# A change to a kernel

A Trainium2 kernel in raw Bass. Each change is traced through the code before it is run; then its result is given, and at the end why.

## The inputs

From the reference program:

~~~python
kernel_name = 'mk_cond_resid_d2_seqx_r8_14b6c7'
~~~

The reference program's inputs, by name, type and shape:

~~~text
x: float32 [64, 32, 512]
itok_B_6_15: int32 [64]
itok_B_3_7: int32 [64]
L0_cond_base_weight: float32 [512, 512]
L0_cond_base_bias: float32 [512]
L0_cond_lora_A_w: float32 [32, 16, 512]
L0_cond_lora_B_w: float32 [32, 512, 16]
L1_cond_A: float32 [8, 512, 16]
L1_cond_B: float32 [8, 16, 512]
~~~

## The kernel

This version passes the check below.

~~~python
from contextlib import ExitStack
import concourse.bass as bass
from concourse import mybir
F32 = mybir.dt.float32
F32R = mybir.dt.float32r
I32 = mybir.dt.int32
U32 = mybir.dt.uint32
ALU = mybir.AluOpType
ACT = mybir.ActivationFunctionType
P = 128
B, S, D = 64, 32, 512
R = 16
N0, N1 = 32, 8
C = D // P
NB = P // S
NBLK = B * S // P
PAIRS = NBLK // 2
WARM_UPS = 11
L0, L1 = 0, 1
HI, LO = 0, 1
GROUPS = (N0 + N1) * R // P
G_COL, BB_COL = D, D + P
ROW = BB_COL + 4
def two_lora_layers(nc, x, ids0, ids1, weight, bias, lora_a, lora_b, l1_a, l1_b, out):
    x_blocks = x.rearrange("(k a) s d -> k (a s) d", a=NB)
    out_blocks = out.rearrange("(k a) s d -> k (a s) d", a=NB)
    ctx = ExitStack()
    with ctx:
        def sb(name, shape, dtype=F32):
            return ctx.enter_context(nc.sbuf_tensor(name, shape, dtype))
        def sem(name):
            return ctx.enter_context(nc.semaphore(name))
        ids = sb("ids", [1, NBLK, 2, NB], I32)
        w_rows = sb("w_rows", [P, C, D])
        a_rows = sb("a_rows", [P, C, D])
        bw_rows = sb("bw_rows", [P, P, R])
        a1_rows = sb("a1_rows", [N1 * C, P, R])
        b1_rows = sb("b1_rows", [P, D])
        bias_all = sb("bias_all", [P, D])
        x_in = sb("x_in", [P, 2, D])
        ident = sb("ident", [P, P])
        batch_mask = sb("batch_mask", [P, NB, S])
        wd = sb("wd", [P, 2, C, P + D + P], F32R)
        table0_rounded = sb("table0_rounded", [P, N0, 2, C, R], F32R)
        table1_rounded = sb("table1_rounded", [P, N1, 2, C, R], F32R)
        bw_cols = sb("bw_cols", [P, C, N0 * R])
        b1_cols = sb("b1_cols", [P, C, P])
        bw_by_rank = sb("bw_by_rank", [P, R, P])
        a1_by_rank = sb("a1_by_rank", [N1 * C, R, P])
        row_ends = sb("row_ends", [P, GROUPS, ROW - D])
        ids_all = sb("ids_all", [P, 2, NBLK, NB], I32)
        ids_all_f = sb("ids_all_f", [P, 2, NBLK, NB])
        rank_mask = sb("rank_mask", [P, 2, NB])
        row_of_rank = sb("row_of_rank", [P, 2, NB], I32)
        row_of_rank_f = sb("row_of_rank_f", [P, 2, NB])
        row_terms = sb("row_terms", [P, NBLK, 2, NB])
        row_sums = sb("row_sums", [P, NBLK])
        rows = sb("rows", [P, NBLK], U32)
        rows_now = [sb("rows_now_even", [P, 1], U32), sb("rows_now_odd", [P, 1], U32)]
        bias_b1_terms = sb("bias_b1_terms", [P, D])
        gathered_rows = sb("gathered_rows", [P, 2, ROW])
        xt = sb("xt", [P, 2, C, 2, P], F32R)
        up_rows = sb("up_rows", [P, 2, 2, D], F32R)
        bb_sel = sb("bb_sel", [P, 2, 1])
        g_sel = sb("g_sel", [P, 2, NB, 2, R])
        u_blocks = sb("u_blocks", [P, P])
        u_own = sb("u_own", [P, P])
        u_sel = sb("u_sel", [P, 2, P], F32R)
        warm = sb("warm", [P, P])
        y = sb("y", [P, 2, D])
        psum = ctx.enter_context(nc.psum_tensor("psum", [P, 8, D], F32))
        banks = [psum[:, i, :] for i in range(8)]
        U, EDGE_U, XT = 4, 5, 7
        HALF = D // 2
        W_LEFT, D_AT, U_AT = (0, P), (P + D, 0), ((1, HALF), (0, 0))
        def products(slot):
            return psum[:, 2 * slot:2 * slot + 2, W_LEFT[slot]:W_LEFT[slot] + HALF]
        def u_of(slot):
            at_bank, left = U_AT[slot]
            return psum[:, 2 * slot + at_bank, left:left + P]
        by_rank_dram = nc.dram_tensor("by_rank", (GROUPS * P, ROW), F32, kind="Internal").ap()
        ids_in, a_in, bw_in = sem("ids_in"), sem("a_in"), sem("bw_in")
        w_in = [sem("w_in_first"), sem("w_in_second")]
        a1_in, b1_in, bias_all_in = sem("a1_in"), sem("b1_in"), sem("bias_all_in")
        ids_all_in, table_stored = sem("ids_all_in"), sem("table_stored")
        x_loaded = [sem("x_loaded_even"), sem("x_loaded_odd")]
        gathered = [sem("gathered_even"), sem("gathered_odd")]
        y_stored = [sem("y_stored_even"), sem("y_stored_odd")]
        pool_step, zeros_ready = sem("pool_step"), sem("zeros_ready")
        ident_ready, masks_ready = sem("ident_ready"), sem("masks_ready")
        act_by_rank_ready, dve_by_rank_ready = sem("act_by_rank_ready"), sem("dve_by_rank_ready")
        rows_step, rows_ready, warm_ready = sem("rows_step"), sem("rows_ready"), sem("warm_ready")
        filled = sem("filled")
        act_drained = sem("act_drained")
        dve_drained = sem("dve_drained")
        w_plus = sem("w_plus")
        bias_b1_step, bias_b1_ready = sem("bias_b1_step"), sem("bias_b1_ready")
        xt_filled, u_filled, gh_filled, out_filled = sem("xt_filled"), sem("u_filled"), sem("gh_filled"), sem("out_filled")
        xt_hi_ready, xt_lo_ready = sem("xt_hi_ready"), sem("xt_lo_ready")
        sel0_ready, sel1_ready = sem("sel0_ready"), sem("sel1_ready")
        up_hi_ready, up_ready = sem("up_hi_ready"), sem("up_ready")
        g_ready = sem("g_ready")
        u_blocks_ready, u_own_ready = sem("u_blocks_ready"), sem("u_own_ready")
        u_hi_ready, u_ready = sem("u_hi_ready"), sem("u_ready")
        rows_now_ready, gather_issued = sem("rows_now_ready"), sem("gather_issued")
        y_ready = sem("y_ready")
        FILL_BANKS = 7
        BW_FILL, B1_FILL, W_FILL, G_FILL, A_FILL, C1_FILL, FILLS = 0, 4, (5, 6, 8, 9), 7, 10, (14, 15), 16
        BY_ACT = [f for f in range(FILLS) if f not in (BW_FILL, BW_FILL + 2, B1_FILL, G_FILL)]
        BY_DVE = [f for f in range(FILLS) if f not in (BW_FILL + 1, BW_FILL + 3)]
        def bank(f):
            return banks[(f + EDGE_U - C1_FILL[0]) % FILL_BANKS]
        def wait_drained(engine, f):
            engine.wait_ge(act_drained, sum(g <= f for g in BY_ACT))
            engine.wait_ge(dve_drained, sum(g <= f for g in BY_DVE))
        block = ctx.enter_context(nc.Block())
        @block.sync
        def _(sp):
            w_view = weight.rearrange("(c p) d -> p c d", p=P)
            half = D // 2
            sp.dma_start(bw_rows[:, :, :], lora_b.rearrange("n (c p) r -> (n c) p r", p=P)).then_inc(bw_in, 16)
            sp.dma_start(b1_rows[:, :], l1_b.rearrange("n r d -> (n r) d")).then_inc(b1_in, 16)
            sp.dma_start(w_rows[:, :, 0:half], w_view[:, :, 0:half]).then_inc(w_in[0], 16)
            sp.dma_start(a1_rows[:, :, :], l1_a.rearrange("n (c p) r -> (n c) p r", p=P)).then_inc(a1_in, 16)
            sp.dma_start(w_rows[:, :, half:D], w_view[:, :, half:D]).then_inc(w_in[1], 16)
            sp.dma_start(bias_all[:, :], bias.rearrange("(a n) -> a n", a=1).to_broadcast([P, D])).then_inc(bias_all_in, 16)
            for layer, ids_of in ((L0, ids0), (L1, ids1)):
                sp.dma_start(ids_all[:, layer, :, :].rearrange("p k b -> p (k b)"),
                             ids_of.rearrange("(a k) -> a k", a=1).to_broadcast([P, B])).then_inc(ids_all_in, 16)
            sp.dma_start(x_in[:, 0, :], x_blocks[0, :, :]).then_inc(x_loaded[0], 16)
            sp.dma_start(a_rows[:, :, :], lora_a.rearrange("(g n) r d -> (n r) g d", g=C)).then_inc(a_in, 16)
            for layer, ids_of in ((L0, ids0), (L1, ids1)):
                sp.dma_start(ids[0:1, :, layer, :],
                             ids_of.rearrange("(a k b) -> a k b", a=1, b=NB)).then_inc(ids_in, 16)
            for n, by_rank_part, row in ((N0, bw_by_rank, 0), (N1, a1_by_rank, N0 * R)):
                done = 1 if n == N0 else 2
                sp.wait_ge(act_by_rank_ready, done)
                sp.wait_ge(dve_by_rank_ready, done)
                for c in range(C):
                    view = by_rank_dram[row:row + n * R, c * P:(c + 1) * P].rearrange("(n r) o -> n r o", r=R)
                    sp.dma_start(view, by_rank_part[bass.ds(c, n, step=C), :, :]).then_inc(table_stored, 16)
            sp.wait_ge(zeros_ready, 2)
            sp.wait_ge(bias_b1_ready, 1)
            wait_drained(sp, G_FILL)
            sp.dma_start(by_rank_dram.rearrange("(g p) c -> p g c", p=P)[:, :, D:ROW], row_ends[:, :, :]).then_inc(table_stored, 16)
            sp.dma_start(x_in[:, 1, :], x_blocks[1, :, :]).then_inc(x_loaded[1], 16)
            def load(k, slot):
                sp.wait_ge(xt_filled, k - 1)
                sp.dma_start(x_in[:, slot, :], x_blocks[k, :, :]).then_inc(x_loaded[slot], 16)
            def store(k, slot):
                sp.wait_ge(y_ready, k + 1)
                sp.dma_start(out_blocks[k, :, :], y[:, slot, :]).then_inc(y_stored[slot], 16)
            load(2, 0)
            with sp.Fori(0, PAIRS - 2) as i:
                load(i * 2 + 3, 1)
                store(i * 2, 0)
                load(i * 2 + 4, 0)
                store(i * 2 + 1, 1)
            load(NBLK - 1, 1)
            for k in range(NBLK - 4, NBLK - 1):
                store(k, k % 2)
            for half in range(2):
                cols = slice(half * HALF, (half + 1) * HALF)
                sp.wait_ge(y_ready, NBLK + half)
                sp.dma_start(out_blocks[NBLK - 1, :, cols], y[:, 1, cols]).then_inc(y_stored[1], 16)
            sp.wait_ge(y_stored[0], 16 * (NBLK // 2))
            sp.wait_ge(y_stored[1], 16 * (NBLK // 2 + 1))
        @block.gpsimd
        def _(pool):
            nc.gpsimd.memset(ident[:, :], 0.0).then_inc(pool_step, 1)
            nc.gpsimd.memset(g_sel[:, :, :, :, :], 0.0).then_inc(pool_step, 1)
            nc.gpsimd.memset(rank_mask[:, :, :], 1.0).then_inc(pool_step, 1)
            nc.gpsimd.memset(batch_mask[:, :, :], 1.0).then_inc(pool_step, 1)
            pool.wait_ge(pool_step, 4)
            nc.gpsimd.affine_select(out=ident[:, :], in_=ident[:, :], compare_op=ALU.not_equal, fill=1.0,
                                    base=0, pattern=[[-1, P]], channel_multiplier=1).then_inc(ident_ready, 1)
            nc.gpsimd.iota(row_of_rank[:, :, :], pattern=[[(N0 - 1) * R, 2], [-2 * R, NB]], base=0,
                           channel_multiplier=1).then_inc(pool_step, 1)
            bands = ((rank_mask[:, :, :], [[-R, 2], [-2 * R, NB]], [[R, 2], [2 * R, NB]], R),
                     (batch_mask[:, :, :], [[-S, NB], [0, S]], [[S, NB], [0, S]], S))
            for band, below, above, height in bands:
                nc.gpsimd.affine_select(out=band, in_=band, compare_op=ALU.is_ge, fill=0.0, base=0,
                                        pattern=below, channel_multiplier=1).then_inc(pool_step, 1)
            pool.wait_ge(pool_step, 7)
            for band, below, above, height in bands:
                nc.gpsimd.affine_select(out=band, in_=band, compare_op=ALU.is_ge, fill=0.0, base=height - 1,
                                        pattern=above, channel_multiplier=-1).then_inc(masks_ready, 1)
            for s in range(2):
                nc.gpsimd.affine_select(out=g_sel[:, s, :, :, :], in_=g_sel[:, s, :, :, :],
                                        compare_op=ALU.not_equal, fill=1.0, base=0, pattern=[[-1, P]],
                                        channel_multiplier=1).then_inc(masks_ready, 1)
            nc.gpsimd.memset(row_ends[:, :, BB_COL - D:ROW - D], 0.0).then_inc(zeros_ready, 1)
            nc.gpsimd.memset(row_ends[:, GROUPS - 1, 0:P], 0.0).then_inc(zeros_ready, 1)
            def gather(k, slot, free=True):
                if free:
                    pool.wait_ge(g_ready, k - 1)
                    pool.wait_ge(up_ready, k - 1)
                nc.gpsimd.tensor_copy(rows_now[slot][:, :], rows[:, bass.ds(k, 1)]).then_inc(rows_now_ready, 1)
                pool.wait_ge(rows_now_ready, k + 1)
                pool.sem_inc(gather_issued, 1)
                nc.gpsimd.indirect_dma_start(out=gathered_rows[:, slot, :], out_offset=None, in_=by_rank_dram[:, :],
                                             in_offset=bass.IndirectOffsetOnAxis(ap=rows_now[slot][:, :], axis=0),
                                             ).then_inc(gathered[slot], 16)
            def up_low(k, slot):
                pool.wait_ge(up_hi_ready, k + 1)
                nc.gpsimd.tensor_tensor(out=up_rows[:, slot, LO, :], in0=gathered_rows[:, slot, 0:D],
                                        in1=up_rows[:, slot, HI, :], op=ALU.subtract).then_inc(up_ready, 1)
            def step(k, slot):
                up_low(k, slot)
                gather(k + 2, slot)
            pool.wait_ge(ident_ready, 1)
            for half in range(2):
                pool.wait_ge(w_in[half], 16)
                for oc in range(half * C // 2, (half + 1) * C // 2):
                    diagonal = w_rows[:, oc, oc * P:(oc + 1) * P]
                    nc.gpsimd.tensor_tensor(out=diagonal, in0=diagonal, in1=ident[:, :],
                                            op=ALU.add).then_inc(w_plus, 1)
            pool.wait_ge(bias_all_in, 16)
            pool.wait_ge(b1_in, 16)
            nc.gpsimd.tensor_tensor(out=bias_b1_terms[:, :], in0=b1_rows[:, :], in1=bias_all[:, :],
                                    op=ALU.mult).then_inc(bias_b1_step, 1)
            pool.wait_ge(ids_all_in, 32)
            nc.gpsimd.tensor_scalar(out=ids_all_f[:, :, :, :], in0=ids_all[:, :, :, :], scalar1=float(R), scalar2=None,
                                    op0=ALU.mult).then_inc(rows_step, 1)
            pool.wait_ge(masks_ready, 1)
            nc.gpsimd.tensor_copy(row_of_rank_f[:, :, :], row_of_rank[:, :, :]).then_inc(rows_step, 1)
            pool.wait_ge(rows_step, 2)
            for layer in (L0, L1):
                nc.gpsimd.tensor_tensor(
                    out=row_terms[:, :, layer, :], in0=ids_all_f[:, layer, :, :],
                    in1=row_of_rank_f[:, layer, :].unsqueeze(1).to_broadcast([P, NBLK, NB]),
                    op=ALU.add).then_inc(rows_step, 1)
            pool.wait_ge(rows_step, 4)
            for layer in (L0, L1):
                nc.gpsimd.tensor_tensor(
                    out=row_terms[:, :, layer, :], in0=row_terms[:, :, layer, :],
                    in1=rank_mask[:, layer, :].unsqueeze(1).to_broadcast([P, NBLK, NB]),
                    op=ALU.mult).then_inc(rows_step, 1)
            pool.wait_ge(rows_step, 6)
            nc.gpsimd.tensor_tensor(out=row_terms[:, :, L0, :], in0=row_terms[:, :, L0, :],
                                    in1=row_terms[:, :, L1, :], op=ALU.add).then_inc(rows_step, 1)
            pool.wait_ge(rows_step, 7)
            nc.gpsimd.tensor_tensor(out=row_terms[:, :, L0, 0:2], in0=row_terms[:, :, L0, 0:2],
                                    in1=row_terms[:, :, L0, 2:4], op=ALU.add).then_inc(rows_step, 1)
            pool.wait_ge(rows_step, 8)
            nc.gpsimd.tensor_tensor(out=row_sums[:, :].unsqueeze(2), in0=row_terms[:, :, L0, 0:1],
                                    in1=row_terms[:, :, L0, 1:2], op=ALU.add).then_inc(rows_step, 1)
            pool.wait_ge(rows_step, 9)
            nc.gpsimd.tensor_copy(rows[:, :], row_sums[:, :]).then_inc(rows_ready, 1)
            pool.wait_ge(rows_ready, 1)
            pool.wait_ge(table_stored, (2 * C + 1) * 16)
            gather(0, 0, free=False)
            gather(1, 1, free=False)
            step(0, 0)
            with pool.Fori(0, PAIRS - 2) as i:
                step(i * 2 + 1, 1)
                step(i * 2 + 2, 0)
            step(NBLK - 3, 1)
            up_low(NBLK - 2, 0)
            up_low(NBLK - 1, 1)
        def adapters_of(engine, k, layer):
            _, values = nc.values_load_multi_w_load_instructions(
                ids[0:1, bass.ds(k, 1), layer, :], engines=[engine.engine], min_val=0,
                max_val=(N0, N1)[layer] - 1,
                skip_runtime_bounds_check_because="the inputs index the adapter tables")
            return values
        @block.tensor
        def _(pe):
            def fill_room(f):
                if f >= FILL_BANKS:
                    wait_drained(pe, f - FILL_BANKS)
            pe.wait_ge(warm_ready, 1)
            for _ in range(WARM_UPS):
                nc.tensor.matmul(banks[XT][:, 0:P], warm[:, :], warm[:, :], start=True, stop=True)
            pe.wait_ge(ident_ready, 1)
            pe.wait_ge(bw_in, 16)
            for q in range(4):
                for r in range(4):
                    last = nc.tensor.transpose(bank(BW_FILL + q)[:, r * P:(r + 1) * P], bw_rows[:, :, 4 * q + r],
                                               ident[:, :])
                last.then_inc(filled, 1)
            pe.wait_ge(b1_in, 16)
            for c in range(C):
                last = nc.tensor.transpose(bank(B1_FILL)[:, c * P:(c + 1) * P], b1_rows[:, c * P:(c + 1) * P],
                                           ident[:, :])
            last.then_inc(filled, 1)
            def w_fills(chunks):
                for c in chunks:
                    fill_room(W_FILL[c])
                    if c % 2 == 0:
                        pe.wait_ge(w_in[c // 2], 16)
                        pe.wait_ge(w_plus, c + 2)
                    for oc in range(C):
                        last = nc.tensor.transpose(bank(W_FILL[c])[:, oc * P:(oc + 1) * P],
                                                   w_rows[:, oc, c * P:(c + 1) * P], ident[:, :])
                    last.then_inc(filled, 1)
            w_fills(range(C // 2))
            wait_drained(pe, B1_FILL)
            for g in range(4):
                for oc in range(C):
                    last = nc.tensor.matmul(bank(G_FILL)[:, g * P:(g + 1) * P], bw_cols[:, oc, g * P:(g + 1) * P],
                                            b1_cols[:, oc, :], start=(oc == 0), stop=(oc == C - 1))
            last.then_inc(filled, 1)
            w_fills(range(C // 2, C))
            def transpose_x(pair, slot):
                pe.wait_ge(x_loaded[slot], pair * 16 + 16)
                for c in range(C):
                    last = nc.tensor.transpose(banks[XT][:, c * P:(c + 1) * P], x_in[:, slot, c * P:(c + 1) * P],
                                               ident[:, :])
                last.then_inc(xt_filled, 1)
            transpose_x(0, 0)
            pe.wait_ge(a_in, 16)
            for g in range(4):
                fill_room(A_FILL + g)
                for c in range(C):
                    last = nc.tensor.transpose(bank(A_FILL + g)[:, c * P:(c + 1) * P],
                                               a_rows[:, g, c * P:(c + 1) * P], ident[:, :])
                last.then_inc(filled, 1)
            for h in range(2):
                fill_room(C1_FILL[h])
                for c in range(C // 2):
                    cols = slice((h * C // 2 + c) * P, (h * C // 2 + c + 1) * P)
                    for oc in range(C):
                        last = nc.tensor.matmul(bank(C1_FILL[h])[:, c * P:(c + 1) * P], w_rows[:, oc, cols],
                                                b1_cols[:, oc, :], start=(oc == 0), stop=(oc == C - 1))
                last.then_inc(filled, 1)
            HALVES = ((HI, HI), (HI, LO), (LO, HI))
            def base(k, slot, chunks, with_d=True, halves=range(2)):
                left = W_LEFT[slot]
                regions = [(left, left + HALF, P), (left, left + HALF, P + HALF)]
                if with_d:
                    at_bank, at = U_AT[slot]
                    start = min(at, left)
                    regions[at_bank] = (start, start + HALF + P, min(D_AT[slot], P + at_bank * HALF))
                for c in chunks:
                    for n, (x_part, w_part) in enumerate(HALVES):
                        for half in halves:
                            start, end, col = regions[half]
                            last = nc.tensor.matmul(psum[:, 2 * slot + half, start:end], xt[:, slot, c, x_part, :],
                                                    wd[:, w_part, c, col:col + end - start],
                                                    start=(c == 0 and n == 0), stop=(c == C - 1 and n == 2))
                if with_d and C - 1 in chunks and U_AT[slot][0] in halves:
                    last.then_inc(u_filled, 1)
            def edge_d(slot):
                for c in range(C):
                    for n, (x_part, d_part) in enumerate(HALVES):
                        last = nc.tensor.matmul(banks[EDGE_U][:, 0:P], xt[:, slot, c, x_part, :],
                                                wd[:, d_part, c, D_AT[slot]:D_AT[slot] + P],
                                                start=(c == 0 and n == 0), stop=(c == C - 1 and n == 2))
                last.then_inc(u_filled, 1)
            def wait_x(k):
                pe.wait_ge(xt_hi_ready, k + 1)
                pe.wait_ge(xt_lo_ready, k + 1)
            def wait_d(k):
                pe.wait_ge(sel0_ready, k + 1)
                pe.wait_ge(sel1_ready, k + 1)
            def add_gh(k, slot):
                pe.wait_ge(u_own_ready, k + 1)
                pe.wait_ge(g_ready, k + 1)
                nc.tensor.matmul(banks[U][:, 0:P], g_sel[:, slot, :, :, :], u_own[:, :],
                                 start=True, stop=True).then_inc(gh_filled, 1)
            def up(k, slot, by_half=False):
                pe.wait_ge(up_ready, k + 1)
                pe.wait_ge(u_ready, k + 1)
                for half in range(2):
                    for u_part, r_part in HALVES:
                        last = nc.tensor.matmul(products(slot)[:, half, :], u_sel[:, u_part, :],
                                                up_rows[:, slot, r_part, half * HALF:(half + 1) * HALF],
                                                start=False, stop=True, skip_group_check=True)
                    if half == 1 or by_half:
                        last.then_inc(out_filled, 1)
            def step(pair, slot, y_free=True):
                k = pair * 2 + slot
                wait_x(k)
                transpose_x(pair + slot, 1 - slot)
                wait_d(k)
                if y_free:
                    pe.wait_ge(y_ready, k - 1)
                base(k, slot, [0])
                add_gh(k - 1, 1 - slot)
                base(k, slot, range(1, C - 1))
                up(k - 1, 1 - slot)
                base(k, slot, [C - 1])
            wait_drained(pe, A_FILL + 1)
            wait_x(0)
            transpose_x(0, 1)
            base(0, 0, range(C), with_d=False)
            wait_d(0)
            edge_d(0)
            pe.wait_ge(masks_ready, 4)
            step(0, 1, y_free=False)
            with pe.Fori(1, PAIRS - 1) as i:
                step(i, 0)
                step(i, 1)
            step(PAIRS - 1, 0)
            wait_x(NBLK - 1)
            wait_d(NBLK - 1)
            pe.wait_ge(y_ready, NBLK - 2)
            d_half, other_half = U_AT[1][0], 1 - U_AT[1][0]
            base(NBLK - 1, 1, range(0, C // 2), halves=[d_half])
            add_gh(NBLK - 2, 0)
            base(NBLK - 1, 1, range(C // 2, C), halves=[d_half])
            base(NBLK - 1, 1, [0], halves=[other_half])
            up(NBLK - 2, 0)
            add_gh(NBLK - 1, 1)
            base(NBLK - 1, 1, range(1, C), halves=[other_half])
            up(NBLK - 1, 1, by_half=True)
        def by_adapter(fill, n):
            return bank(fill)[:, :].rearrange("p (c n r) -> p n c r", c=C, n=n)
        def by_rank(fill, n):
            return bank(fill)[:, :].rearrange("p (r n c) -> p c n r", n=n, c=C)
        def ranks_of_bw(q):
            return bw_cols[:, :, :].rearrange("p c (n r) -> p c n r", r=R)[:, :, :, 4 * q:4 * q + 4]
        def c1_by_adapter(h):
            return bank(C1_FILL[h])[:, 0:D // 2].rearrange("p (c n r) -> p n c r", c=C // 2, r=R)
        def selected(slot, b, layer):
            col = D_AT[slot] + (b * 2 + layer) * R
            return wd[:, :, :, col:col + R]
        @block.scalar
        def _(act):
            def copy(dst, src):
                return nc.scalar.activation(dst, src, ACT.Copy)
            for q in (1, 3):
                act.wait_ge(filled, BW_FILL + q + 1)
                copy(ranks_of_bw(q), by_rank(BW_FILL + q, N0)).then_inc(act_drained, 1)
            act.wait_ge(bw_in, 16)
            copy(bw_by_rank[:, 0:R // 2, :], bw_rows[:, :, 0:R // 2].rearrange("p o r -> p r o")).then_inc(act_by_rank_ready, 1)
            def w_high(chunks):
                for c in chunks:
                    act.wait_ge(filled, W_FILL[c] + 1)
                    copy(wd[:, HI, c, P:P + D], bank(W_FILL[c])[:, :]).then_inc(act_drained, 1)
            w_high(range(C // 2))
            act.wait_ge(a1_in, 16)
            copy(a1_by_rank[:, 0:R // 2, :], a1_rows[:, :, 0:R // 2].rearrange("p o r -> p r o")).then_inc(act_by_rank_ready, 1)
            w_high(range(C // 2, C))
            def xt_high(k, slot, free=True):
                act.wait_ge(xt_filled, k + 1)
                if free:
                    act.wait_ge(u_filled, k - 1)
                copy(xt[:, slot, :, HI, :], banks[XT].rearrange("p (c m) -> p c m", c=C)).then_inc(xt_hi_ready, 1)
            def select(k, slot, n0, free=True):
                if free:
                    act.wait_ge(u_filled, k - 1)
                for b in range(NB):
                    last = copy(selected(slot, b, L0), table0_rounded[:, bass.ds(n0[b], 1), :, :, :])
                last.then_inc(sel0_ready, 1)
            def up_high(k, slot, pair, free=True):
                act.wait_ge(gathered[slot], pair * 16 + 16)
                if free:
                    act.wait_ge(u_filled, k)
                copy(up_rows[:, slot, HI, :], gathered_rows[:, slot, 0:D]).then_inc(up_hi_ready, 1)
            def u_high(k):
                act.wait_ge(gh_filled, k + 1)
                copy(u_sel[:, HI, :], banks[U][:, 0:P]).then_inc(u_hi_ready, 1)
            def step(k, slot, pair):
                up_high(k, slot, pair)
                xt_high(k + 1, 1 - slot)
                u_high(k - 1)
                select(k + 1, 1 - slot, adapters_of(act, k + 1, L0))
            act.wait_ge(ids_in, 32)
            xt_high(0, 0, free=False)
            for g in range(4):
                act.wait_ge(filled, A_FILL + g + 1)
                copy(table0_rounded[:, g * 8:g * 8 + 8, 0, :, :], by_adapter(A_FILL + g, 8)).then_inc(act_drained, 1)
            first_n0 = [adapters_of(act, s, L0) for s in range(2)]
            for h in range(2):
                act.wait_ge(filled, C1_FILL[h] + 1)
                chunks = slice(h * C // 2, (h + 1) * C // 2)
                copy(table1_rounded[:, :, 0, chunks, :], c1_by_adapter(h)).then_inc(act_drained, 1)
            wait_drained(act, A_FILL + 3)
            select(0, 0, first_n0[0], free=False)
            xt_high(1, 1, free=False)
            select(1, 1, first_n0[1], free=False)
            up_high(0, 0, 0, free=False)
            with act.Fori(0, PAIRS - 1) as i:
                step(i * 2 + 1, 1, i)
                step(i * 2 + 2, 0, i + 1)
            up_high(NBLK - 1, 1, PAIRS - 1)
            u_high(NBLK - 2)
            u_high(NBLK - 1)
        @block.vector
        def _(dve):
            nc.vector.memset(warm[:, :], 0.0).then_inc(warm_ready, 1)
            def low(dst, whole, high):
                return nc.vector.tensor_tensor(out=dst, in0=whole, in1=high, op=ALU.subtract)
            for q in (0, 2):
                dve.wait_ge(filled, BW_FILL + q + 1)
                nc.vector.tensor_copy(ranks_of_bw(q), by_rank(BW_FILL + q, N0)).then_inc(dve_drained, 1)
            dve.wait_ge(filled, B1_FILL + 1)
            nc.vector.tensor_copy(b1_cols[:, :, :],
                                  bank(B1_FILL)[:, :].rearrange("p (c m) -> p c m", c=C)).then_inc(dve_drained, 1)
            dve.wait_ge(bw_in, 16)
            nc.vector.tensor_copy(bw_by_rank[:, R // 2:R, :],
                                  bw_rows[:, :, R // 2:R].rearrange("p o r -> p r o")).then_inc(dve_by_rank_ready, 1)
            def w_low(chunks):
                for c in chunks:
                    dve.wait_ge(act_drained, sum(g <= W_FILL[c] for g in BY_ACT))
                    low(wd[:, LO, c, P:P + D], bank(W_FILL[c])[:, :], wd[:, HI, c, P:P + D]).then_inc(dve_drained, 1)
            w_low(range(C // 2))
            dve.wait_ge(a1_in, 16)
            nc.vector.tensor_copy(a1_by_rank[:, R // 2:R, :],
                                  a1_rows[:, :, R // 2:R].rearrange("p o r -> p r o")).then_inc(dve_by_rank_ready, 1)
            dve.wait_ge(bias_b1_step, 1)
            dve.wait_ge(zeros_ready, 2)
            nc.vector.reduce_sum(row_ends[:, GROUPS - 1, BB_COL - D:BB_COL - D + 1], bias_b1_terms[:, :],
                                 axis=mybir.AxisListType.X).then_inc(bias_b1_ready, 1)
            dve.wait_ge(filled, G_FILL + 1)
            nc.vector.tensor_copy(row_ends[:, 0:N0 * R // P, 0:P],
                                  bank(G_FILL)[:, :].rearrange("p (g m) -> p g m", m=P)).then_inc(dve_drained, 1)
            w_low(range(C // 2, C))
            def xt_low(k, slot):
                dve.wait_ge(xt_hi_ready, k + 1)
                low(xt[:, slot, :, LO, :], banks[XT].rearrange("p (c m) -> p c m", c=C),
                    xt[:, slot, :, HI, :]).then_inc(xt_lo_ready, 1)
            def select(k, slot, n1, free=True):
                if free:
                    dve.wait_ge(u_filled, k - 1)
                for b in range(NB):
                    last = nc.vector.tensor_copy(selected(slot, b, L1), table1_rounded[:, bass.ds(n1[b], 1), :, :, :])
                last.then_inc(sel1_ready, 1)
            def select_g(slot, n1, pair):
                dve.wait_ge(gathered[slot], pair * 16 + 16)
                nc.vector.tensor_copy(bb_sel[:, slot, :], gathered_rows[:, slot, BB_COL:BB_COL + 1])
                for b in range(NB):
                    ranks = slice(2 * R * b, 2 * R * b + R)
                    last = nc.vector.tensor_copy(g_sel[ranks, slot, b, L1, :],
                                                 gathered_rows[ranks, slot, bass.ds(n1[b] * R + G_COL, R)])
                last.then_inc(g_ready, 1)
            def transpose_u(k, slot, source):
                dve.wait_ge(u_filled, k + 1)
                nc.vector.transpose(out=u_blocks[:, :], in_=source).then_inc(u_blocks_ready, 1)
                dve.wait_ge(u_blocks_ready, k + 1)
                dve.wait_ge(g_ready, k + 1)
                nc.vector.scalar_tensor_tensor(out=u_own[:, :], in0=u_blocks[:, :], scalar=bb_sel[:, slot, :],
                                               in1=batch_mask[:, :, :].rearrange("p b s -> p (b s)"),
                                               op0=ALU.add, op1=ALU.mult).then_inc(u_own_ready, 1)
            def u_split(k):
                dve.wait_ge(u_hi_ready, k + 1)
                low(u_sel[:, LO, :], banks[U][:, 0:P], u_sel[:, HI, :]).then_inc(u_ready, 1)
            def finish(k, pair, slot, stored=True):
                dve.wait_ge(out_filled, k + 1)
                if stored:
                    dve.wait_ge(y_stored[slot], pair * 16)
                nc.vector.tensor_tensor(out=y[:, slot, :].rearrange("p (h n) -> p h n", h=2), in0=products(slot),
                                        in1=bias_all[:, :].rearrange("p (h n) -> p h n", h=2),
                                        op=ALU.add).then_inc(y_ready, 1)
            def step(k, slot, last_pair, next_pair, stored=True, deferred_g=None, first=False):
                transpose_u(k - 1, 1 - slot, banks[EDGE_U][:, 0:P] if first else u_of(1 - slot))
                xt_low(k + 1, 1 - slot)
                n1 = adapters_of(dve, k + 1, L1)
                next_g = (1 - slot, n1, next_pair)
                u_split(k - 1)
                if deferred_g is not None:
                    select_g(*deferred_g)
                select(k + 1, 1 - slot, n1)
                if not first:
                    select_g(*next_g)
                finish(k - 1, last_pair, 1 - slot, stored)
                return next_g
            xt_low(0, 0)
            for g in range(4):
                dve.wait_ge(act_drained, sum(h <= A_FILL + g for h in BY_ACT))
                low(table0_rounded[:, g * 8:g * 8 + 8, 1, :, :], by_adapter(A_FILL + g, 8),
                    table0_rounded[:, g * 8:g * 8 + 8, 0, :, :]).then_inc(dve_drained, 1)
            dve.wait_ge(ids_in, 32)
            first_n1 = [adapters_of(dve, s, L1) for s in range(2)]
            for h in range(2):
                chunks = slice(h * C // 2, (h + 1) * C // 2)
                dve.wait_ge(act_drained, sum(g <= C1_FILL[h] for g in BY_ACT))
                low(table1_rounded[:, :, 1, chunks, :], c1_by_adapter(h),
                    table1_rounded[:, :, 0, chunks, :]).then_inc(dve_drained, 1)
            wait_drained(dve, C1_FILL[1])
            select(0, 0, first_n1[0], free=False)
            xt_low(1, 1)
            select(1, 1, first_n1[1], free=False)
            select_g(0, first_n1[0], 0)
            dve.wait_ge(bias_all_in, 16)
            third_g = step(1, 1, 0, 1, stored=False, deferred_g=(1, first_n1[1], 0), first=True)
            step(2, 0, 0, 1, stored=False, deferred_g=third_g)
            with dve.Fori(1, PAIRS - 1) as i:
                step(i * 2 + 1, 1, i, i + 1)
                step(i * 2 + 2, 0, i, i + 1)
            transpose_u(NBLK - 2, 0, u_of(0))
            u_split(NBLK - 2)
            dve.wait_ge(gh_filled, NBLK - 1)
            transpose_u(NBLK - 1, 1, u_of(1))
            finish(NBLK - 2, PAIRS - 1, 0)
            u_split(NBLK - 1)
            dve.wait_ge(y_stored[1], (PAIRS - 1) * 16)
            for half in range(2):
                cols = slice(half * HALF, (half + 1) * HALF)
                dve.wait_ge(out_filled, NBLK + half)
                nc.vector.tensor_tensor(out=y[:, 1, cols], in0=products(1)[:, half, :], in1=bias_all[:, cols],
                                        op=ALU.add).then_inc(y_ready, 1)
_INPUTS = ["x", "itok_B_6_15", "itok_B_3_7", "L0_cond_base_weight", "L0_cond_base_bias",
           "L0_cond_lora_A_w", "L0_cond_lora_B_w", "L1_cond_A", "L1_cond_B"]
def kernel(**inputs):
    import numpy as np
    import concourse.bacc as bacc
    from concourse.bass_utils import run_bass_kernel_spmd
    nc = bacc.Bacc("TRN2", target_bir_lowering=False, num_devices=1)
    arrays, args = {}, []
    for name in _INPUTS:
        a = np.ascontiguousarray(inputs[name])
        arrays[f"in_{name}"] = a
        args.append(nc.dram_tensor(f"in_{name}", a.shape, mybir.dt.from_np(a.dtype), kind="ExternalInput").ap())
    out = nc.dram_tensor("out", (B, S, D), F32, kind="ExternalOutput").ap()
    two_lora_layers(nc, *args, out)
    return run_bass_kernel_spmd(nc, [arrays], core_ids=[0]).results[0]["out"]
~~~

## The check

Each version is built for the chip and then run in the instruction-level simulator with its race detector on. The run must end, and the outputs must be finite and agree with the reference within bounds. A version can fail by a data race, a semaphore race, a deadlock, NaN or inf, wrong values, a read of memory that it has not written, or a refusal by the build. The simulator fills memory that was never written with NaN and refuses most reads of bytes that still belong to an earlier tile. The race detector takes semaphore waits and drains, with what follows from them, as order. Queue order serves between TensorE's matmuls and transposes, except in the row-tile case below; on another engine it does not order a compute instruction's write after an earlier compute instruction's read, whatever the distance. It also counts as data races, when nothing orders them, two engines on one PSUM bank and 32-partition quadrant, reads included; two matmuls from different row tiles of one tiling mode into one bank and quadrant; and two Pool instructions in which different Q7 cores both read or both write the same 16 partitions, the cores being counted from each operand's start partition. A wait on an engine's compute instruction covers its earlier compute instructions. Most reads of SBUF or PSUM bytes last written under another tensor's name are refused, padding included.

## Change 1, to the kernel above

~~~diff
--- before.py
+++ after.py
@@ -22,7 +22,7 @@
 G_COL, BB_COL = D, D + P
 ROW = BB_COL + 4
 def two_lora_layers(nc, x, ids0, ids1, weight, bias, lora_a, lora_b, l1_a, l1_b, out):
-    x_blocks = x.rearrange("(k a) s d -> k (a s) d", a=NB)
+    x_squares_of = x.rearrange("(k b) s (g e) -> k g s b e", b=NB, g=P // S)
     out_blocks = out.rearrange("(k a) s d -> k (a s) d", a=NB)
     ctx = ExitStack()
     with ctx:
@@ -37,7 +37,7 @@
         a1_rows = sb("a1_rows", [N1 * C, P, R])
         b1_rows = sb("b1_rows", [P, D])
         bias_all = sb("bias_all", [P, D])
-        x_in = sb("x_in", [P, 2, D])
+        x_squares = sb("x_squares", [P, 2, NB, P])
         ident = sb("ident", [P, P])
         batch_mask = sb("batch_mask", [P, NB, S])
         wd = sb("wd", [P, 2, C, P + D + P], F32R)
@@ -63,14 +63,14 @@
         up_rows = sb("up_rows", [P, 2, 2, D], F32R)
         bb_sel = sb("bb_sel", [P, 2, 1])
         g_sel = sb("g_sel", [P, 2, NB, 2, R])
-        u_blocks = sb("u_blocks", [P, P])
         u_own = sb("u_own", [P, P])
         u_sel = sb("u_sel", [P, 2, P], F32R)
         warm = sb("warm", [P, P])
         y = sb("y", [P, 2, D])
         psum = ctx.enter_context(nc.psum_tensor("psum", [P, 8, D], F32))
         banks = [psum[:, i, :] for i in range(8)]
-        U, EDGE_U, XT = 4, 5, 7
+        U, EDGE_U, U_BLOCKS, XT = 4, 5, 6, 7
+        u_blocks = banks[U_BLOCKS][:, 0:P]
         HALF = D // 2
         W_LEFT, D_AT, U_AT = (0, P), (P + D, 0), ((1, HALF), (0, 0))
         def products(slot):
@@ -110,12 +110,18 @@
         BY_DVE = [f for f in range(FILLS) if f not in (BW_FILL + 1, BW_FILL + 3)]
         def bank(f):
             return banks[(f + EDGE_U - C1_FILL[0]) % FILL_BANKS]
+        def chunk(rows_of, c):
+            return rows_of.rearrange("p (g c i) -> p c g i", g=P // S, c=C)[:, c, :, :]
         def wait_drained(engine, f):
             engine.wait_ge(act_drained, sum(g <= f for g in BY_ACT))
             engine.wait_ge(dve_drained, sum(g <= f for g in BY_DVE))
         block = ctx.enter_context(nc.Block())
         @block.sync
         def _(sp):
+            def load_squares(k, slot):
+                for g in range(P // S):
+                    sp.dma_start(x_squares[g * S:(g + 1) * S, slot, :, :],
+                                 x_squares_of[k, g, :, :, :]).then_inc(x_loaded[slot], 16)
             w_view = weight.rearrange("(c p) d -> p c d", p=P)
             half = D // 2
             sp.dma_start(bw_rows[:, :, :], lora_b.rearrange("n (c p) r -> (n c) p r", p=P)).then_inc(bw_in, 16)
@@ -127,7 +133,7 @@
             for layer, ids_of in ((L0, ids0), (L1, ids1)):
                 sp.dma_start(ids_all[:, layer, :, :].rearrange("p k b -> p (k b)"),
                              ids_of.rearrange("(a k) -> a k", a=1).to_broadcast([P, B])).then_inc(ids_all_in, 16)
-            sp.dma_start(x_in[:, 0, :], x_blocks[0, :, :]).then_inc(x_loaded[0], 16)
+            load_squares(0, 0)
             sp.dma_start(a_rows[:, :, :], lora_a.rearrange("(g n) r d -> (n r) g d", g=C)).then_inc(a_in, 16)
             for layer, ids_of in ((L0, ids0), (L1, ids1)):
                 sp.dma_start(ids[0:1, :, layer, :],
@@ -143,10 +149,10 @@
             sp.wait_ge(bias_b1_ready, 1)
             wait_drained(sp, G_FILL)
             sp.dma_start(by_rank_dram.rearrange("(g p) c -> p g c", p=P)[:, :, D:ROW], row_ends[:, :, :]).then_inc(table_stored, 16)
-            sp.dma_start(x_in[:, 1, :], x_blocks[1, :, :]).then_inc(x_loaded[1], 16)
+            load_squares(1, 1)
             def load(k, slot):
                 sp.wait_ge(xt_filled, k - 1)
-                sp.dma_start(x_in[:, slot, :], x_blocks[k, :, :]).then_inc(x_loaded[slot], 16)
+                load_squares(k, slot)
             def store(k, slot):
                 sp.wait_ge(y_ready, k + 1)
                 sp.dma_start(out_blocks[k, :, :], y[:, slot, :]).then_inc(y_stored[slot], 16)
@@ -287,13 +293,13 @@
             def w_fills(chunks):
                 for c in chunks:
                     fill_room(W_FILL[c])
-                    if c % 2 == 0:
-                        pe.wait_ge(w_in[c // 2], 16)
-                        pe.wait_ge(w_plus, c + 2)
                     for oc in range(C):
                         last = nc.tensor.transpose(bank(W_FILL[c])[:, oc * P:(oc + 1) * P],
-                                                   w_rows[:, oc, c * P:(c + 1) * P], ident[:, :])
+                                                   chunk(w_rows[:, oc, :], c), ident[:, :])
                     last.then_inc(filled, 1)
+            pe.wait_ge(w_in[0], 16)
+            pe.wait_ge(w_in[1], 16)
+            pe.wait_ge(w_plus, C)
             w_fills(range(C // 2))
             wait_drained(pe, B1_FILL)
             for g in range(4):
@@ -302,27 +308,19 @@
                                             b1_cols[:, oc, :], start=(oc == 0), stop=(oc == C - 1))
             last.then_inc(filled, 1)
             w_fills(range(C // 2, C))
-            def transpose_x(pair, slot):
-                pe.wait_ge(x_loaded[slot], pair * 16 + 16)
-                for c in range(C):
-                    last = nc.tensor.transpose(banks[XT][:, c * P:(c + 1) * P], x_in[:, slot, c * P:(c + 1) * P],
-                                               ident[:, :])
-                last.then_inc(xt_filled, 1)
-            transpose_x(0, 0)
             pe.wait_ge(a_in, 16)
             for g in range(4):
                 fill_room(A_FILL + g)
                 for c in range(C):
                     last = nc.tensor.transpose(bank(A_FILL + g)[:, c * P:(c + 1) * P],
-                                               a_rows[:, g, c * P:(c + 1) * P], ident[:, :])
+                                               chunk(a_rows[:, g, :], c), ident[:, :])
                 last.then_inc(filled, 1)
             for h in range(2):
                 fill_room(C1_FILL[h])
                 for c in range(C // 2):
-                    cols = slice((h * C // 2 + c) * P, (h * C // 2 + c + 1) * P)
                     for oc in range(C):
-                        last = nc.tensor.matmul(bank(C1_FILL[h])[:, c * P:(c + 1) * P], w_rows[:, oc, cols],
-                                                b1_cols[:, oc, :], start=(oc == 0), stop=(oc == C - 1))
+                        last = nc.tensor.matmul(bank(C1_FILL[h])[:, c * P:(c + 1) * P],
+                                                chunk(w_rows[:, oc, :], h * C // 2 + c), b1_cols[:, oc, :], start=(oc == 0), stop=(oc == C - 1))
                 last.then_inc(filled, 1)
             HALVES = ((HI, HI), (HI, LO), (LO, HI))
             def base(k, slot, chunks, with_d=True, halves=range(2)):
@@ -372,7 +370,6 @@
             def step(pair, slot, y_free=True):
                 k = pair * 2 + slot
                 wait_x(k)
-                transpose_x(pair + slot, 1 - slot)
                 wait_d(k)
                 if y_free:
                     pe.wait_ge(y_ready, k - 1)
@@ -383,7 +380,6 @@
                 base(k, slot, [C - 1])
             wait_drained(pe, A_FILL + 1)
             wait_x(0)
-            transpose_x(0, 1)
             base(0, 0, range(C), with_d=False)
             wait_d(0)
             edge_d(0)
@@ -438,12 +434,14 @@
                 if free:
                     act.wait_ge(u_filled, k - 1)
                 copy(xt[:, slot, :, HI, :], banks[XT].rearrange("p (c m) -> p c m", c=C)).then_inc(xt_hi_ready, 1)
-            def select(k, slot, n0, free=True):
+            def select(k, slot, free=True):
                 if free:
                     act.wait_ge(u_filled, k - 1)
-                for b in range(NB):
-                    last = copy(selected(slot, b, L0), table0_rounded[:, bass.ds(n0[b], 1), :, :, :])
-                last.then_inc(sel0_ready, 1)
+                for layer, ready, table in ((L0, sel0_ready, table0_rounded), (L1, sel1_ready, table1_rounded)):
+                    n = adapters_of(act, k, layer)
+                    for b in range(NB):
+                        last = copy(selected(slot, b, layer), table[:, bass.ds(n[b], 1), :, :, :])
+                    last.then_inc(ready, 1)
             def up_high(k, slot, pair, free=True):
                 act.wait_ge(gathered[slot], pair * 16 + 16)
                 if free:
@@ -454,23 +452,22 @@
                 copy(u_sel[:, HI, :], banks[U][:, 0:P]).then_inc(u_hi_ready, 1)
             def step(k, slot, pair):
                 up_high(k, slot, pair)
+                u_high(k - 1)
                 xt_high(k + 1, 1 - slot)
-                u_high(k - 1)
-                select(k + 1, 1 - slot, adapters_of(act, k + 1, L0))
+                select(k + 1, 1 - slot)
             act.wait_ge(ids_in, 32)
             xt_high(0, 0, free=False)
             for g in range(4):
                 act.wait_ge(filled, A_FILL + g + 1)
                 copy(table0_rounded[:, g * 8:g * 8 + 8, 0, :, :], by_adapter(A_FILL + g, 8)).then_inc(act_drained, 1)
-            first_n0 = [adapters_of(act, s, L0) for s in range(2)]
             for h in range(2):
                 act.wait_ge(filled, C1_FILL[h] + 1)
                 chunks = slice(h * C // 2, (h + 1) * C // 2)
                 copy(table1_rounded[:, :, 0, chunks, :], c1_by_adapter(h)).then_inc(act_drained, 1)
             wait_drained(act, A_FILL + 3)
-            select(0, 0, first_n0[0], free=False)
+            select(0, 0, free=False)
             xt_high(1, 1, free=False)
-            select(1, 1, first_n0[1], free=False)
+            select(1, 1, free=False)
             up_high(0, 0, 0, free=False)
             with act.Fori(0, PAIRS - 1) as i:
                 step(i * 2 + 1, 1, i)
@@ -508,16 +505,15 @@
             nc.vector.tensor_copy(row_ends[:, 0:N0 * R // P, 0:P],
                                   bank(G_FILL)[:, :].rearrange("p (g m) -> p g m", m=P)).then_inc(dve_drained, 1)
             w_low(range(C // 2, C))
+            def x_turn(k, slot, loads):
+                dve.wait_ge(x_loaded[slot], loads * 16 * (P // S))
+                nc.vector.transpose(out=banks[XT].rearrange("p (c b s) -> p b c s", c=C, b=NB),
+                                    in_=x_squares[:, slot, :, :].rearrange("p b (c i) -> p b c i", c=C),
+                                    ).then_inc(xt_filled, 1)
             def xt_low(k, slot):
                 dve.wait_ge(xt_hi_ready, k + 1)
                 low(xt[:, slot, :, LO, :], banks[XT].rearrange("p (c m) -> p c m", c=C),
                     xt[:, slot, :, HI, :]).then_inc(xt_lo_ready, 1)
-            def select(k, slot, n1, free=True):
-                if free:
-                    dve.wait_ge(u_filled, k - 1)
-                for b in range(NB):
-                    last = nc.vector.tensor_copy(selected(slot, b, L1), table1_rounded[:, bass.ds(n1[b], 1), :, :, :])
-                last.then_inc(sel1_ready, 1)
             def select_g(slot, n1, pair):
                 dve.wait_ge(gathered[slot], pair * 16 + 16)
                 nc.vector.tensor_copy(bb_sel[:, slot, :], gathered_rows[:, slot, BB_COL:BB_COL + 1])
@@ -528,10 +524,10 @@
                 last.then_inc(g_ready, 1)
             def transpose_u(k, slot, source):
                 dve.wait_ge(u_filled, k + 1)
-                nc.vector.transpose(out=u_blocks[:, :], in_=source).then_inc(u_blocks_ready, 1)
+                nc.vector.transpose(out=u_blocks, in_=source).then_inc(u_blocks_ready, 1)
                 dve.wait_ge(u_blocks_ready, k + 1)
                 dve.wait_ge(g_ready, k + 1)
-                nc.vector.scalar_tensor_tensor(out=u_own[:, :], in0=u_blocks[:, :], scalar=bb_sel[:, slot, :],
+                nc.vector.scalar_tensor_tensor(out=u_own[:, :], in0=u_blocks, scalar=bb_sel[:, slot, :],
                                                in1=batch_mask[:, :, :].rearrange("p b s -> p (b s)"),
                                                op0=ALU.add, op1=ALU.mult).then_inc(u_own_ready, 1)
             def u_split(k):
@@ -546,18 +542,20 @@
                                         op=ALU.add).then_inc(y_ready, 1)
             def step(k, slot, last_pair, next_pair, stored=True, deferred_g=None, first=False):
                 transpose_u(k - 1, 1 - slot, banks[EDGE_U][:, 0:P] if first else u_of(1 - slot))
-                xt_low(k + 1, 1 - slot)
+                x_turn(k + 1, 1 - slot, next_pair + 1)
                 n1 = adapters_of(dve, k + 1, L1)
                 next_g = (1 - slot, n1, next_pair)
                 u_split(k - 1)
+                xt_low(k + 1, 1 - slot)
                 if deferred_g is not None:
                     select_g(*deferred_g)
-                select(k + 1, 1 - slot, n1)
                 if not first:
                     select_g(*next_g)
                 finish(k - 1, last_pair, 1 - slot, stored)
                 return next_g
+            x_turn(0, 0, 1)
             xt_low(0, 0)
+            x_turn(1, 1, 1)
             for g in range(4):
                 dve.wait_ge(act_drained, sum(h <= A_FILL + g for h in BY_ACT))
                 low(table0_rounded[:, g * 8:g * 8 + 8, 1, :, :], by_adapter(A_FILL + g, 8),
@@ -569,10 +567,7 @@
                 dve.wait_ge(act_drained, sum(g <= C1_FILL[h] for g in BY_ACT))
                 low(table1_rounded[:, :, 1, chunks, :], c1_by_adapter(h),
                     table1_rounded[:, :, 0, chunks, :]).then_inc(dve_drained, 1)
-            wait_drained(dve, C1_FILL[1])
-            select(0, 0, first_n1[0], free=False)
             xt_low(1, 1)
-            select(1, 1, first_n1[1], free=False)
             select_g(0, first_n1[0], 0)
             dve.wait_ge(bias_all_in, 16)
             third_g = step(1, 1, 0, 1, stored=False, deferred_g=(1, first_n1[1], 0), first=True)
~~~

### Trace

1. Hunks in order.
 - `x_blocks` becomes `x_squares_of`, indexed k, g, s, b, e; `x_in` becomes `x_squares` [P,2,4,128], the same bytes.
 - SBUF `u_blocks` goes; it is now bank 6, columns 0:128.
 - `chunk(rows_of, c)` takes columns g*128 + c*32 + i.
 - `load_squares` issues four DMAs of 32 partitions, 64 on `x_loaded[slot]` per block.
 - PE: w fills now wait both halves and `w_plus` 4 up front; w, a and C1 fills use `chunk`; every `transpose_x` goes.
 - ACT: `select` takes both layers, incrementing `sel0_ready` and `sel1_ready`; `u_high` moves before `xt_high`.
 - DVE: `x_turn` writes bank 7 and increments `xt_filled`; its `select` goes, and `wait_drained(dve, C1_FILL[1])` with it; `xt_low` moves behind `u_split`; `x_turn(1, 1, 1)` stands right after `xt_low(0, 0)`.

2. Layout. The load puts x[batch b, s, g*128+e] at partition g*32+s, slot, b, e. `x_turn` reads blocks (b, c) of 32 columns and writes them at (c, b, s). The result is partition g*32+i, column c*128+b*32+s, holding feature g*128+c*32+i. `chunk` c puts exactly that feature at contraction partition g*32+i for W, A and C1. All three tables agree with xt. G contracts over `bw_cols` and `b1_cols`, which keep their contiguous order on both sides. Values are consistent.

3. Operand legality. The DVE writes fp32, a 4-byte dtype, into PSUM from an SBUF source. `scalar_tensor_tensor` takes one PSUM tensor, `u_blocks`; its scalar and mask are in SBUF. That respects the one-PSUM-input rule in the Trainium skill's PSUM page. Whether the builder takes the 4-D pattern in `nc.vector.transpose` is not shown; each dimension pair is a whole set of 32-wide blocks, and the pattern fits three free dimensions. Nothing printed refuses it.

4. Load counts. Block 0: four DMAs give 64, and `x_turn(0,0,1)` waits 1*16*4 = 64. Block 2: `load(2,0)` waits `xt_filled` 1, then the count reaches 128; `step(1,1,0,1)` calls `x_turn(2,0,2)`, waiting 128. Loop i=1: `step(3,1,1,2)` turns block 4 with 3*64 = 192, and `step(4,0,1,2)` turns block 5 in slot 1 with 192. Last trip, i=6 (PAIRS = 8): `step(14,0,6,7)` turns block 15, waiting 512, its eighth load. Counts close, and every wait is for the full sum before the next load can be issued.

5. Can the DVE stall on `x_loaded[1]` in the prologue? SP issues `load_squares(1, 1)` after table stores, `bias_b1_ready` and the G_FILL drain. All DVE work behind those stands before `x_turn(0, 0, 1)`. No cycle here. In step k ACT waits `gh_filled` k, reached by PE step k once `sel*_ready` and `xt_*_ready` are k+1, which were given in step k-1. The new order of `u_high` and `xt_high` does not close a cycle.

6. First writer of bank 7: PE warm-ups write `banks[XT]`. The DVE has waited `filled` values that come from later PE transposes, so `x_turn(0, 0, 1)` is ordered behind them.

7. What orders `x_turn(1, 1, 1)` behind `xt_low(0, 0)`? The latter reads bank 7 and increments `xt_lo_ready` to 1. The next DVE instruction waits only `x_loaded[1] >= 64`. SP's path to those DMAs goes through `wait_drained(sp, G_FILL)`, fill 7, and earlier semaphores; none counts `xt_lo_ready`. PE does wait it, in `wait_x(0)`, but nothing returns from there before this write. It is a DVE write to bytes an earlier DVE instruction reads, with queue order alone, which the check does not accept. This one stays open: a race.

8. Is the loop guilty of the same? In step k, `x_turn(k+1)` follows `transpose_u(k-1)`, inside which the DVE waits `u_blocks_ready >= k`. That transpose was issued after the previous step's `xt_low(k)`, and the wait covers earlier instructions. So loop trips are ordered. ACT's reading of bank 7 is ordered too, since `xt_low` waited `xt_hi_ready`. Only the prologue pair lacks it.

9. `table1_rounded` now has a reader on ACT. Its LO part is written by the DVE `low(table1_rounded[:, :, 1, chunks, :], ...)`, counted as fills 14 and 15 in `dve_drained`. Before `select(0, 0)` ACT executes `wait_drained(act, A_FILL + 3)`, that is f = 13: `act_drained` 10 and `dve_drained` 12. The two C1 lows make `dve_drained` 13 and 14, which ACT never awaits. `free=False` skips the other wait. The L1 copies read all of part 0 and part 1, so they race with the DVE writes; if they came early they would meet unwritten bytes. By timing the DVE can be through, since four L0 copies and a register load stand in between, but nothing orders it.

10. Banks 5 and 6. `bank(f)` is (f+5)%7 in effect, so fill 14 is bank 5 and fill 15 bank 6. `edge_d` writes bank 5 after `wait_d(0)`. Formerly `sel1_ready` came from the DVE after its C1 drains; now it comes from ACT, which awaits none of them. So the PE write is unordered with the DVE's read of bank 5. Likewise the first `transpose_u` writes bank 6 behind the DVE's own read of fill 15, waiting only `u_filled` and nothing that covers that read. Banks 0 to 3 hold fills up to 12 and are covered by the f = 11 and f = 13 waits.

11. Remaining: `xt` and `wd` slot reuse still waits `u_filled >= k-1` on ACT, and the DVE's `xt_low` follows `xt_hi_ready`. `select_g` still has its adapter values. These close.

12. Weighing. Layout, load counts and progress hold. Step 7 is a write after a read on the DVE with no wait on any schedule; steps 9 and 10 add an unordered ACT read of the LO table and unordered bank reuse, all following from the lost C1 drain wait. A read of unwritten bytes in step 9 is only possible, not certain, while the race is present by construction. The forecast is a data race, with a builder refusal of the strided transpose as the lesser risk.

Verdict before the run: it fails with a data race (chance of passing: 4 in 100).

### Result

The version was refused by the build.

~~~text
AssertionError: matmul: the stationary operand (lhsT) lowers to [[2048, 128], [128, 4], [1, 32]], which must be a [K, M] pattern with exactly one free dimension (got 3 dims including the partition dim); slice or rearrange lhsT so its free dims merge (the compiler back end: "RHS AP can only have one free dimension")
  line 603, in kernel: two_lora_layers(nc, *args, out)
  line 273, in two_lora_layers: @block.tensor
  line 303, in _: w_fills(range(C // 2))
  line 297, in w_fills: last = nc.tensor.transpose(bank(W_FILL[c])[:, oc * P:(oc + 1) * P],
~~~

## Trying a fix

The message shows a stationary operand with two free dimensions, [128, 4] and [1, 32]; a matmul takes one. `chunk` picks columns g*128 + c*32 + i, whose g and i steps cannot merge, and `transpose` passes it as lhsT. The W fill at line 297 stops first; the A and C1 fills use the same helper. The change brought `chunk` in. A repair needs a one-step column choice that still matches `x_turn`. Columns 4*m + c with m = g*32 + i are g*128 + 4*i + c, which stay in the part that `load_squares` gives to group g. So `chunk` and the read of `x_turn` change together, and every load stays. Steps 7, 9 and 10 name the missing waits behind this refusal; one DVE wait and a wider ACT drain wait supply them.

~~~diff
--- before.py
+++ after.py
@@ -112,5 +112,5 @@
             return banks[(f + EDGE_U - C1_FILL[0]) % FILL_BANKS]
         def chunk(rows_of, c):
-            return rows_of.rearrange("p (g c i) -> p c g i", g=P // S, c=C)[:, c, :, :]
+            return rows_of.rearrange("p (m c) -> p c m", c=C)[:, c, :]
         def wait_drained(engine, f):
             engine.wait_ge(act_drained, sum(g <= f for g in BY_ACT))
@@ -465,5 +465,5 @@
                 chunks = slice(h * C // 2, (h + 1) * C // 2)
                 copy(table1_rounded[:, :, 0, chunks, :], c1_by_adapter(h)).then_inc(act_drained, 1)
-            wait_drained(act, A_FILL + 3)
+            wait_drained(act, C1_FILL[1])
             select(0, 0, free=False)
             xt_high(1, 1, free=False)
@@ -509,5 +509,5 @@
                 dve.wait_ge(x_loaded[slot], loads * 16 * (P // S))
                 nc.vector.transpose(out=banks[XT].rearrange("p (c b s) -> p b c s", c=C, b=NB),
-                                    in_=x_squares[:, slot, :, :].rearrange("p b (c i) -> p b c i", c=C),
+                                    in_=x_squares[:, slot, :, :].rearrange("p b (i c) -> p b c i", c=C),
                                     ).then_inc(xt_filled, 1)
             def xt_low(k, slot):
@@ -556,4 +556,5 @@
             x_turn(0, 0, 1)
             xt_low(0, 0)
+            dve.wait_ge(xt_lo_ready, 1)
             x_turn(1, 1, 1)
             for g in range(4):
~~~

Each stationary operand becomes 128 columns at step 4, and X, W, A and C1 share one feature order. The ACT wait reaches 14 DVE drains, all issued without needing `sel0_ready`, so it closes no cycle; through `wait_d(0)` and `u_filled` it also covers banks 5 and 6. The DVE wait covers bank 7. The main risk is the builder or simulator refusing, or ordering differently, the strided 4-D operands of `nc.vector.transpose`. Chance of passing: 66 in 100.

The patched version passed the check.

The run confirms that the build takes the step-4 operands and the strided `nc.vector.transpose`; no run tested either wait alone, and the patched version was not run on a chip. The patch cures the fault and keeps the change. "Each stationary operand becomes 128 columns at step 4" is false: only those from `chunk` do. The L0 copies of `select(0, 0)` now wait for the C1 drains too, which they do not need; by the code, a wait between its L0 and L1 copies would be enough, but no run shown tried it.

## Why change 1 failed

The message itself supplies the rule: the stationary operand must be a `[K, M]` pattern with one free dimension, and the data operand of `nc.tensor.transpose` is the stationary one. Here the two dimensions merge only where the outer step equals the inner count times the inner step. For `g` to merge with `i` it would have to step 32. Before the change the slice `w_rows[:, oc, c * P:(c + 1) * P]` was one contiguous run, and the A and C1 operands were sliced the same way.

On a chip. The build refuses this version, so no program exists and nothing reaches a chip.

The trace in hindsight. Step 3 was incomplete. Under "Operand legality" it tested only the DVE transpose and `scalar_tensor_tensor`, and never the TensorE operands. Its closing "Nothing printed refuses it" speaks of the DVE transpose alone, and holds. Step 2 worked out `chunk`'s column order for values but never wrote its steps as a TensorE lhsT. Every lhsT of the kernel before the change reduces to one free dimension, even `bw_rows[:, :, 4 * q + r]` and `g_sel[:, slot, :, :, :]`; that was a hint. Step 12 and the verdict were right that the version fails but wrong on the kind: they forecast a data race, and the only refusal they weighed was that of the DVE's strided transpose, a form with three free dimensions that the patched version also uses.

Steps 7, 9 and 10 name further faults by the check's order rules; the build stopped before any of them could show, and no run had them alone. The patched version orders all three. `x_turn(1, 1, 1)` now waits `xt_lo_ready` 1. `wait_drained(act, C1_FILL[1])` asks for `act_drained` 12 and `dve_drained` 14 instead of 10 and 12, which covers the LO table and, through `sel1_ready` and `u_filled`, banks 5 and 6.

To carry over. When a change gives a TensorE transpose or matmul a rearranged stationary operand, write out its [step, count] pairs and check that the free dimensions merge into one, before tracing values or races.
